# A change to a kernel

A Trainium2 kernel in raw Bass. Each change is traced through the code before it is run; then its result is given, and at the end why.

## The kernel

This version passes the check below.

~~~python
from contextlib import ExitStack
import concourse.bass as bass
from concourse import mybir
NF = 27
P = 128
ONE_HOT = (11, 12, 14, 15, 18, 19, 24, 25)
def dlrm_tower(nc, dense_ctx, ids, tables, w_top1, b_top1, w_top2, b_top2, w_top3, out):
    fp32 = mybir.dt.float32
    fp32r = mybir.dt.float32r
    fp16 = mybir.dt.float16
    u32 = mybir.dt.uint32
    ACT = mybir.ActivationFunctionType
    ALU = mybir.AluOpType
    B, ND = dense_ctx.shape
    D = tables[0].shape[1]
    H1, H2 = w_top1.shape[1], w_top2.shape[1]
    CH = B // P
    PAD = 32
    NS = P // PAD
    NG = P // NS
    STEP = 8
    NSTEP = NG // STEP
    QF = 4
    GATHERED = [f for f in range(NF) if f not in ONE_HOT]
    BATCHES = [GATHERED[i:i + QF] for i in range(0, len(GATHERED), QF)]
    NB = len(BATCHES)
    NT = len(ONE_HOT)
    V = tables[ONE_HOT[0]].shape[0]
    KT = 8
    VP = V // KT
    VP16 = VP // 16 * 16
    RING = 8
    EARLY = NB
    NK = (NF - 1) // 2
    PITCH = NF + NK
    KC = 3
    NR = NF // KC
    NP = NR * NK
    SPARE = P - NP
    DENSE = [range(0, SPARE), range(SPARE, ND), range(ND, ND)]
    KROWS = [NP + len(r) for r in DENSE]
    O1, O2 = H1 // P, H2 // P
    def runs(features):
        found = []
        for i, f in enumerate(features):
            if found and f == found[-1][1] + found[-1][2]:
                found[-1][2] += 1
            else:
                found.append([i, f, 1])
        return found
    def pair_row(n, m):
        return n * NF - n * (n + 1) // 2 + (m - n - 1)
    def w1_pieces():
        for n in range(NF - 1):
            count = min(NK, NF - 1 - n)
            yield pair_row(n, n + 1), count, n // NR, NK * (n % NR), 1
        for m in range(NK):
            for c in range(KC):
                lo, hi = max(m + NF - NK, c * NR), min(NF, (c + 1) * NR)
                if lo < hi:
                    k = m + NF - 1 - lo
                    yield pair_row(m, lo), hi - lo, c, NK * (lo - c * NR) + k, NK - 1
        for c, r in enumerate(DENSE):
            if len(r):
                yield NF * (NF - 1) // 2 + r.start, len(r), c, NP, 1
    W1_PIECES = list(w1_pieces())
    ctx = ExitStack()
    with ctx:
        def sb(name, shape, dt=fp32):
            return ctx.enter_context(nc.sbuf_tensor(name, shape, dt))
        def ps(name, shape):
            return ctx.enter_context(nc.psum_tensor(name, shape, fp32))
        def sem(name):
            return ctx.enter_context(nc.semaphore(name))
        ids_sb = sb("ids_sb", [P, CH, NF], u32)
        rows = [sb(f"rows{i}", [P, len(GATHERED), D]) for i in range(2)]
        rows_t = sb("rows_t", [D, CH, NG, NS, PAD])
        table = [sb(f"table{i}", [VP, KT, D]) for i in range(3)]
        table_hi = [sb(f"table_hi{i}", [VP, KT, D], fp32r) for i in range(3)]
        table_lo = [sb(f"table_lo{i}", [VP, KT, D], fp32r) for i in range(2)]
        one_hot = sb("one_hot", [VP, RING, B], fp32r)
        id_less_row = sb("id_less_row", [VP, NT, B], fp16)
        ids_f = sb("ids_f", [P, CH, NT])
        ids_t = sb("ids_t", [NT, B], fp16)
        pick = sb("pick", [NT, NT], fp16)
        first_row = sb("first_row", [P, 1])
        dots = sb("dots", [P, NF, NG])
        sym = sb("sym", [P, PAD, PITCH])
        pairs = sb("pairs", [P, NF, NK])
        z_t = sb("z_t", [P, CH, KC, P])
        h1 = sb("h1", [P, O1, P])
        h2 = sb("h2", [P, O2, P])
        y_sb = sb("y_sb", [P, CH])
        w1_sb = sb("w1_sb", [P, KC, H1])
        w2_sb = sb("w2_sb", [P, O1, H2])
        w3_sb = sb("w3_sb", [P, O2])
        b1_sb = sb("b1_sb", [P, O1])
        b2_sb = sb("b2_sb", [P, O2])
        dense_sb = sb("dense_sb", [P, CH, ND])
        dense_t = sb("dense_t", [ND, CH, P])
        ident = sb("ident", [P, P])
        ps_t = [ps(f"ps_t{i}", [P, QF, P]) for i in range(2)]
        ps_g = [ps(f"ps_g{i}", [P, STEP, P]) for i in range(2)]
        ps_rows = [ps_g[0][:, 0:4, :], ps_g[0][:, 4:8, :]]
        ps_ids = [ps_g[1][:, 0:4, :], ps_g[1][:, 4:8, :]]
        ps_act = ps("ps_act", [P, 4, P])
        ps_dve = ps("ps_dve", [P, 4, P])
        def mlp_banks(c):
            return (ps_act, ps_dve) if c < CH - 1 else (ps_g[0][:, 0:4, :], ps_g[0][:, 4:8, :])
        def ps_z(c):
            first, second = mlp_banks(c)
            return first[0:NP, 0:1, :], second[0:NP, 0:KC - 1, :]
        def ps_h(c, k, outputs):
            return mlp_banks(c)[k // (outputs // 2)][:, k % (outputs // 2), :]
        def ps_y(c):
            return mlp_banks(c)[0][:, 3, 0:1]
        Z_CHUNKS = [range(0, 1), range(1, KC)]
        Z_AT = NB - 2
        pads = rows_t[:, :, :, :, NF:PAD].rearrange("d c g s f -> d c (g s) f")
        sym_pairs = sym[:].rearrange("p n m -> p (n m)")[:, 1:1 + NF * (PITCH + 1)].rearrange(
            "p (n k) -> p n k", k=PITCH + 1)[:, :, 0:NK]
        ids_loaded = sem("ids_loaded")
        gathered = [[sem(f"gathered{i}_{q}") for q in range(NB)] for i in range(2)]
        dense_loaded = sem("dense_loaded")
        w1_loaded = sem("w1_loaded")
        w23_loaded = sem("w23_loaded")
        biases_loaded = sem("biases_loaded")
        ident_cleared = sem("ident_cleared")
        ident_ready = sem("ident_ready")
        pads_ready = sem("pads_ready")
        dense_transposed = sem("dense_transposed")
        dense_copied = sem("dense_copied")
        dense_placed = sem("dense_placed")
        rows_transposed = sem("rows_transposed")
        ids_converted = sem("ids_converted")
        ids_transposed = sem("ids_transposed")
        ids_t_ready = sem("ids_t_ready")
        pick_ready = sem("pick_ready")
        first_row_ready = sem("first_row_ready")
        ids_spread = sem("ids_spread")
        id_less_row_ready = sem("id_less_row_ready")
        table_loaded = [sem(f"table_loaded{i}") for i in range(3)]
        hi_ready = sem("hi_ready")
        lo_ready = sem("lo_ready")
        one_hot_ready = sem("one_hot_ready")
        one_hot_used = sem("one_hot_used")
        looked_up_copied = sem("looked_up_copied")
        products_done = sem("products_done")
        dots_by_dve = sem("dots_by_dve")
        dots_by_act = sem("dots_by_act")
        sym_blocks = sem("sym_blocks")
        pairs_ready = sem("pairs_ready")
        columns_repeated = sem("columns_repeated")
        z_transposed = sem("z_transposed")
        z_first = sem("z_first")
        z_rest = sem("z_rest")
        rows_t_copied = sem("rows_t_copied")
        layer1_done = sem("layer1_done")
        h1_first = sem("h1_first")
        h1_second = sem("h1_second")
        layer2_done = sem("layer2_done")
        h2_by_act = sem("h2_by_act")
        h2_by_dve = sem("h2_by_dve")
        layer3_done = sem("layer3_done")
        y_copied = sem("y_copied")
        out_stored = sem("out_stored")
        block = ctx.enter_context(nc.Block())
        @block.sync
        def _(sp):
            sp.dma_start(ids_sb[:], ids.rearrange("(p c) f -> p c f", c=CH)).then_inc(ids_loaded, 16)
            pieces = list(W1_PIECES)
            def load_w1(count):
                for row, count, c, p0, step in [pieces.pop(0) for _ in range(min(count, len(pieces)))]:
                    sp.dma_start(w1_sb[p0:p0 + step * (count - 1) + 1:step, c, :],
                                 w_top1[row:row + count, :]).then_inc(w1_loaded, 16)
            for t, f in enumerate(ONE_HOT):
                if t >= 3:
                    sp.wait_ge(lo_ready, t - 2)
                rows_of = tables[f].rearrange("(p k) d -> p k d", k=KT)
                sp.dma_start(table[t % 3][0:VP16], rows_of[0:VP16]).then_inc(table_loaded[t % 3], 16)
                sp.dma_start(table[t % 3][VP16:VP], rows_of[VP16:VP]).then_inc(table_loaded[t % 3], 16)
                if t == 1:
                    sp.dma_start(dense_sb[:], dense_ctx.rearrange("(p c) f -> p c f", c=CH)).then_inc(dense_loaded, 16)
                if t >= 2:
                    load_w1(6)
            load_w1(len(pieces))
            sp.dma_start(w2_sb[:], w_top2.rearrange("(p k) n -> p k n", k=O1)).then_inc(w23_loaded, 16)
            sp.dma_start(w3_sb[:], w_top3.rearrange("(p k) o -> p (k o)", k=O2)).then_inc(w23_loaded, 16)
            sp.dma_start(b1_sb[:], b_top1.rearrange("(p k) -> p k", k=O1)).then_inc(biases_loaded, 16)
            sp.dma_start(b2_sb[:], b_top2.rearrange("(p k) -> p k", k=O2)).then_inc(biases_loaded, 16)
            sp.wait_ge(dense_copied, 1)
            for k, r in enumerate(DENSE):
                if len(r):
                    sp.dma_start(z_t[NP:NP + len(r), :, k, :],
                                 dense_t[r.start:r.stop, :, :]).then_inc(dense_placed, 16)
            sp.wait_ge(y_copied, CH)
            sp.dma_start(out.rearrange("(p c) o -> p (c o)", c=CH), y_sb[:]).then_inc(out_stored, 16)
            sp.wait_ge(out_stored, 16)
        @block.gpsimd
        def _(pool):
            nc.gpsimd.memset(ident[:], 0.0).then_inc(ident_cleared, 1)
            pool.wait_ge(ident_cleared, 1)
            nc.gpsimd.affine_select(out=ident[:], in_=ident[:], compare_op=ALU.not_equal, fill=1.0, base=0,
                                    pattern=[[-1, P]], channel_multiplier=1).then_inc(ident_ready, 1)
            nc.gpsimd.iota(first_row[:], pattern=[[0, 1]], base=0, channel_multiplier=-KT,
                           allow_small_or_imprecise_dtypes=True).then_inc(first_row_ready, 1)
            nc.gpsimd.memset(pads[:, CH // 2:CH], 0.0).then_inc(pads_ready, 1)
            pool.wait_ge(ids_loaded, 16)
            for c in range(CH):
                for q, fs in enumerate(BATCHES):
                    if c >= 2:
                        pool.wait_ge(rows_transposed, NB * (c - 2) + q + 1)
                    for i, f in enumerate(fs):
                        nc.gpsimd.indirect_dma_start(
                            out=rows[c % 2][:, QF * q + i, :], out_offset=None, in_=tables[f],
                            in_offset=bass.IndirectOffsetOnAxis(ap=ids_sb[:, c, f:f + 1], axis=0),
                        ).then_inc(gathered[c % 2][q], 16)
        def copy_dots(copy, c, j, s):
            q = slice(PAD * s, PAD * (s + 1))
            return copy(dots[q, :, STEP * j:STEP * (j + 1)].rearrange("n m g -> n g m"),
                        ps_g[(NSTEP * c + j) % 2][q, :, NF * s:NF * (s + 1)])
        def repeat_columns(copy):
            return copy(sym[:, NF - NK:NF, NF:PITCH], sym[:, NF - NK:NF, 0:NK])
        @block.scalar
        def _(act):
            copy = nc.scalar.copy
            def copy_z(c):
                act.wait_ge(z_transposed, 2 * c + 1)
                copy(z_t[0:NP, c, 0:1, :], ps_z(c)[0]).then_inc(z_first, 1)
            def relu1(c):
                if c == 0:
                    act.wait_ge(biases_loaded, 32)
                act.wait_ge(layer1_done, 2 * c + 1)
                for k in range(0, O1 // 2):
                    last = nc.scalar.activation(h1[:, k, :], ps_h(c, k, O1), ACT.Relu, bias=b1_sb[:, k:k + 1])
                last.then_inc(h1_first, 1)
            def relu2(c):
                act.wait_ge(layer2_done, 2 * c + 1)
                for k in range(0, O2 // 2):
                    last = nc.scalar.activation(h2[:, k, :], ps_h(c, k, O2), ACT.Relu, bias=b2_sb[:, k:k + 1])
                last.then_inc(h2_by_act, 1)
            def copy_y(c):
                act.wait_ge(layer3_done, c + 1)
                copy(y_sb[:, c:c + 1], ps_y(c)).then_inc(y_copied, 1)
            def split_hi(t):
                act.wait_ge(table_loaded[t % 3], 32 * (t // 3 + 1))
                if t >= 3:
                    act.wait_ge(one_hot_used, KT * (t - 2))
                copy(table_hi[t % 3][:], table[t % 3][:]).then_inc(hi_ready, 1)
            def subtract_first_row(t):
                act.wait_ge(ids_spread, t + 1)
                nc.scalar.activation(id_less_row[:, t, :], ps_ids[t % 2][0:VP].rearrange("p c b -> p (c b)"),
                                     ACT.Identity, bias=first_row[0:VP, 0:1]).then_inc(id_less_row_ready, 1)
            def copy_looked_up(t):
                act.wait_ge(one_hot_used, KT * (t + 1))
                copy(rows_t[:, :, :, :, ONE_HOT[t]].rearrange("d c g s -> d c s g"),
                     ps_rows[t % 2].rearrange("d c (s g) -> d c s g", s=NS)).then_inc(looked_up_copied, 1)
            def copy_rows_t(b):
                c, q = divmod(b, NB)
                act.wait_ge(rows_transposed, b + 1)
                for i, f, n in runs(BATCHES[q]):
                    last = copy(rows_t[:, c, :, :, f:f + n].rearrange("d g s f -> d f s g"),
                                ps_t[b % 2][:, i:i + n, :].rearrange("d f (s g) -> d f s g", s=NS))
                last.then_inc(rows_t_copied, 1)
            act.wait_ge(ids_transposed, 1)
            copy(ids_t[:], ps_t[0][0:NT, :, :].rearrange("t c p -> t (c p)")).then_inc(ids_t_ready, 1)
            act.wait_ge(first_row_ready, 1)
            split_hi(0)
            subtract_first_row(0)
            subtract_first_row(1)
            split_hi(1)
            for t in range(NT):
                if t + 2 < NT:
                    subtract_first_row(t + 2)
                    split_hi(t + 2)
                copy_looked_up(t)
                if 1 <= t <= EARLY:
                    copy_rows_t(t - 1)
            for c in range(CH):
                for q in range(NB):
                    if q == Z_AT and c > 0:
                        copy_z(c - 1)
                    if q == NB - 1 and c > 0:
                        relu1(c - 1)
                    if NB * c + q >= EARLY:
                        copy_rows_t(NB * c + q)
                    if q == 1 and c > 1:
                        copy_y(c - 2)
                if c > 0:
                    act.wait_ge(sym_blocks, c)
                for j in range(NSTEP):
                    act.wait_ge(products_done, NSTEP * c + j + 1)
                    for s in range(0, NS // 2):
                        last = copy_dots(copy, c, j, s)
                    last.then_inc(dots_by_act, 1)
                if c == CH - 1:
                    act.wait_ge(sym_blocks, c + 1)
                    repeat_columns(copy).then_inc(columns_repeated, 1)
                if c > 0:
                    relu2(c - 1)
            copy_z(CH - 1)
            copy_y(CH - 2)
            relu1(CH - 1)
            relu2(CH - 1)
            copy_y(CH - 1)
        @block.vector
        def _(dve):
            copy = nc.vector.tensor_copy
            def copy_z(c):
                dve.wait_ge(z_transposed, 2 * c + 2)
                copy(z_t[0:NP, c, 1:KC, :], ps_z(c)[1]).then_inc(z_rest, 1)
            def relu1(c):
                if c == 0:
                    dve.wait_ge(biases_loaded, 32)
                dve.wait_ge(layer1_done, 2 * c + 2)
                for k in range(O1 // 2, O1):
                    last = nc.vector.tensor_scalar(h1[:, k, :], ps_h(c, k, O1), b1_sb[:, k:k + 1], 0.0,
                                                   ALU.add, ALU.max)
                last.then_inc(h1_second, 1)
            def relu2(c):
                dve.wait_ge(layer2_done, 2 * c + 2)
                for k in range(O2 // 2, O2):
                    last = nc.vector.tensor_scalar(h2[:, k, :], ps_h(c, k, O2), b2_sb[:, k:k + 1], 0.0,
                                                   ALU.add, ALU.max)
                last.then_inc(h2_by_dve, 1)
            nc.vector.memset(pads[:, 0:CH // 2], 0.0).then_inc(pads_ready, 1)
            dve.wait_ge(ident_ready, 1)
            copy(pick[:], ident[0:NT, 0:NT]).then_inc(pick_ready, 1)
            dve.wait_ge(ids_loaded, 16)
            for i, f, n in runs(ONE_HOT):
                last = copy(ids_f[:, :, i:i + n], ids_sb[:, :, f:f + n])
            last.then_inc(ids_converted, 1)
            for t in range(NT):
                dve.wait_ge(hi_ready, t + 1)
                dve.wait_ge(table_loaded[t % 3], 32 * (t // 3 + 1))
                if t >= 2:
                    dve.wait_ge(one_hot_used, KT * (t - 1))
                nc.vector.tensor_tensor(table_lo[t % 2][:], table[t % 3][:], table_hi[t % 3][:].bitcast(fp32),
                                        ALU.subtract).then_inc(lo_ready, 1)
                dve.wait_ge(id_less_row_ready, t + 1)
                for k in range(KT):
                    i = KT * t + k
                    if i >= RING:
                        dve.wait_ge(one_hot_used, i - RING + 1)
                    nc.vector.tensor_scalar(one_hot[:, i % RING, :], id_less_row[:, t, :], float(k), None,
                                            ALU.is_equal).then_inc(one_hot_ready, 1)
                if t == 1:
                    dve.wait_ge(dense_transposed, 1)
                    copy(dense_t[:], ps_dve[0:ND, :, :]).then_inc(dense_copied, 1)
            for c in range(CH):
                if c > 0:
                    copy_z(c - 1)
                    relu1(c - 1)
                for j in range(NSTEP):
                    dve.wait_ge(products_done, NSTEP * c + j + 1)
                    for s in range(NS // 2, NS):
                        last = copy_dots(copy, c, j, s)
                    last.then_inc(dots_by_dve, 1)
                dve.wait_ge(dots_by_dve, NSTEP * (c + 1))
                dve.wait_ge(dots_by_act, NSTEP * (c + 1))
                nc.vector.transpose(sym[:].rearrange("p n m -> p m n")[:, 0:NF, :], dots[:]).then_inc(sym_blocks, 1)
                dve.wait_ge(sym_blocks, c + 1)
                if c > 0:
                    dve.wait_ge(z_transposed, 2 * c)
                if c < CH - 1:
                    repeat_columns(copy).then_inc(columns_repeated, 1)
                copy(pairs[:, 0:NF - NK, :], sym_pairs[:, 0:NF - NK, :])
                dve.wait_ge(columns_repeated, c + 1)
                copy(pairs[:, NF - NK:NF, :], sym_pairs[:, NF - NK:NF, :]).then_inc(pairs_ready, 1)
                if c > 0:
                    relu2(c - 1)
            copy_z(CH - 1)
            relu1(CH - 1)
            relu2(CH - 1)
        @block.tensor
        def _(pe):
            def spread_ids(t):
                if t >= 2:
                    pe.wait_ge(id_less_row_ready, t - 1)
                nc.tensor.matmul(ps_ids[t % 2].rearrange("p c b -> p (c b)"), pick[:, t:t + 1].to_broadcast([NT, P]), ids_t[:],
                                 start=True, stop=True).then_inc(ids_spread, 1)
            def look_up(t):
                pe.wait_ge(hi_ready, t + 1)
                pe.wait_ge(lo_ready, t + 1)
                if t >= 2:
                    pe.wait_ge(looked_up_copied, t - 1)
                bank = ps_rows[t % 2].rearrange("d c b -> d (c b)")
                for k in range(KT):
                    i = KT * t + k
                    pe.wait_ge(one_hot_ready, i + 1)
                    nc.tensor.matmul(bank, table_hi[t % 3][:, k, :], one_hot[:, i % RING, :],
                                     start=(k == 0), stop=False)
                    last = nc.tensor.matmul(bank, table_lo[t % 2][:, k, :], one_hot[:, i % RING, :],
                                            start=False, stop=(k == KT - 1))
                    last.then_inc(one_hot_used, 1)
            def transpose_rows(b):
                c, q = divmod(b, NB)
                pe.wait_ge(gathered[c % 2][q], 16 * len(BATCHES[q]) * (c // 2 + 1))
                if b >= 2:
                    pe.wait_ge(rows_t_copied, b - 1)
                for i in range(len(BATCHES[q])):
                    last = nc.tensor.transpose(ps_t[b % 2][:, i, :], rows[c % 2][:, QF * q + i, :], ident[:])
                last.then_inc(rows_transposed, 1)
            def multiply_rows(c):
                pe.wait_ge(rows_t_copied, NB * (c + 1))
                if c == 0:
                    pe.wait_ge(looked_up_copied, NT)
                    pe.wait_ge(pads_ready, 2)
                for j in range(NSTEP):
                    t = NSTEP * c + j
                    if t >= 2:
                        pe.wait_ge(dots_by_act, t - 1)
                        pe.wait_ge(dots_by_dve, t - 1)
                    for i in range(STEP):
                        g = STEP * j + i
                        last = nc.tensor.matmul(ps_g[t % 2][:, i, 0:NS * NF],
                                                rows_t[:, c, g, :, :].rearrange("d s f -> d (s f)"),
                                                rows_t[:, c, g, :, 0:NF], start=True, stop=True)
                    last.then_inc(products_done, 1)
            def transpose_pairs(c):
                pe.wait_ge(pairs_ready, c + 1)
                if 0 < c < CH - 1:
                    pe.wait_ge(y_copied, c)
                for bank, ks in zip(ps_z(c), Z_CHUNKS):
                    for j, k in enumerate(ks):
                        last = nc.tensor.transpose(bank[:, j, :],
                                                   pairs[:, NR * k:NR * (k + 1), :].rearrange("p n k -> p (n k)"),
                                                   ident[:])
                    last.then_inc(z_transposed, 1)
            def layer1(c, half):
                if half == 0:
                    if c == 0:
                        pe.wait_ge(dense_copied, 1)
                        pe.wait_ge(dense_placed, 32)
                        pe.wait_ge(w1_loaded, 16 * len(W1_PIECES))
                for o in range(O1 // 2 * half, O1 // 2 * (half + 1)):
                    for k in range(KC):
                        if o == 0 and k == 0:
                            pe.wait_ge(z_first, c + 1)
                        if o == 0 and k == 1:
                            pe.wait_ge(z_rest, c + 1)
                        K = KROWS[k]
                        last = nc.tensor.matmul(ps_h(c, o, O1), w1_sb[0:K, k, o:H1:O1], z_t[0:K, c, k, :],
                                                start=(k == 0), stop=(k == KC - 1))
                last.then_inc(layer1_done, 1)
            def layer2(c):
                if c == 0:
                    pe.wait_ge(w23_loaded, 32)
                pe.wait_ge(h1_first, c + 1)
                for o in range(O2):
                    for k in range(O1):
                        if (o, k) == (0, O1 // 2):
                            pe.wait_ge(h1_second, c + 1)
                        last = nc.tensor.matmul(ps_h(c, o, O2), w2_sb[:, k, o:H2:O2], h1[:, k, :],
                                                start=(k == 0), stop=(k == O1 - 1))
                    last.then_inc(layer2_done, 1)
            def layer3(c):
                for k in range(O2):
                    pe.wait_ge(h2_by_dve if k else h2_by_act, c + 1)
                    last = nc.tensor.matmul(ps_y(c), h2[:, k, :], w3_sb[:, k:k + 1],
                                            start=(k == 0), stop=(k == O2 - 1))
                last.then_inc(layer3_done, 1)
            pe.wait_ge(ident_ready, 1)
            pe.wait_ge(ids_converted, 1)
            for c in range(CH):
                last = nc.tensor.transpose(ps_t[0][0:NT, c, :], ids_f[:, c, :], ident[:])
            last.then_inc(ids_transposed, 1)
            pe.wait_ge(ids_t_ready, 1)
            pe.wait_ge(pick_ready, 1)
            spread_ids(0)
            spread_ids(1)
            pe.wait_ge(dense_loaded, 16)
            for c in range(CH):
                last = nc.tensor.transpose(ps_dve[0:ND, c, :], dense_sb[:, c, :], ident[:])
            last.then_inc(dense_transposed, 1)
            for t in range(NT):
                look_up(t)
                if t + 2 < NT:
                    spread_ids(t + 2)
                if 1 <= t <= EARLY:
                    transpose_rows(t - 1)
            for c in range(CH):
                for q in range(NB):
                    if q == Z_AT and c > 0:
                        transpose_pairs(c - 1)
                    if q == NB - 1 and c > 0:
                        layer1(c - 1, 0)
                    if NB * c + q >= EARLY:
                        transpose_rows(NB * c + q)
                    if q == 1 and c > 1:
                        layer3(c - 2)
                if c > 0:
                    layer1(c - 1, 1)
                multiply_rows(c)
                if c > 0:
                    layer2(c - 1)
            transpose_pairs(CH - 1)
            layer3(CH - 2)
            layer1(CH - 1, 0)
            layer1(CH - 1, 1)
            layer2(CH - 1)
            layer3(CH - 1)
def kernel(**inputs):
    import numpy as np
    import concourse.bacc as bacc
    from concourse.bass_utils import run_bass_kernel_spmd
    nc = bacc.Bacc("TRN2", target_bir_lowering=False, num_devices=1)
    arrays, aps = {}, {}
    for name, value in inputs.items():
        a = np.ascontiguousarray(value)
        arrays[f"in_{name}"] = a.view(np.uint32) if name == "ids" else a
        aps[name] = nc.dram_tensor(f"in_{name}", a.shape, mybir.dt.from_np(arrays[f"in_{name}"].dtype),
                                   kind="ExternalInput").ap()
    out = nc.dram_tensor("out", (inputs["dense_ctx"].shape[0], 1), mybir.dt.float32, kind="ExternalOutput").ap()
    dlrm_tower(nc, aps["dense_ctx"], aps["ids"], [aps[f"tbl_{f}"] for f in range(NF)],
               aps["W_top1"], aps["b_top1"], aps["W_top2"], aps["b_top2"], aps["W_top3"], out)
    return run_bass_kernel_spmd(nc, [arrays], core_ids=[0]).results[0]["out"]
~~~

## The check

Each version is built for the chip and then run in the instruction-level simulator with its race detector on. The run must end, and the outputs must be finite and agree with the reference within bounds. A version can fail by a data race, a semaphore race, a deadlock, NaN or inf, wrong values, a read of memory that it has not written, or a refusal by the build. The simulator fills memory that was never written with NaN and refuses most reads of bytes that still belong to an earlier tile. The race detector takes semaphore waits and drains, with what follows from them, as order. Queue order serves between TensorE's matmuls and transposes, except in the row-tile case below; on another engine it does not order a compute instruction's write after an earlier compute instruction's read, whatever the distance. It also counts as data races, when nothing orders them, two engines on one PSUM bank and 32-partition quadrant, reads included; two matmuls from different row tiles of one tiling mode into one bank and quadrant; and two Pool instructions in which different Q7 cores both read or both write the same 16 partitions, the cores being counted from each operand's start partition. A wait on an engine's compute instruction covers its earlier compute instructions. Most reads of SBUF or PSUM bytes last written under another tensor's name are refused, padding included.

## Change 1, to the kernel above

~~~diff
--- before.py
+++ after.py
@@ -3,7 +3,8 @@
 from concourse import mybir
 NF = 27
 P = 128
-ONE_HOT = (11, 12, 14, 15, 18, 19, 24, 25)
+ONE_HOT = (11, 12, 14, 15, 18, 19, 24, 25, 10)
+FIRST_CHUNK = {10: 2}
 def dlrm_tower(nc, dense_ctx, ids, tables, w_top1, b_top1, w_top2, b_top2, w_top3, out):
     fp32 = mybir.dt.float32
     fp32r = mybir.dt.float32r
@@ -18,19 +19,22 @@
     PAD = 32
     NS = P // PAD
     NG = P // NS
+    LIVE = P - PAD + NF
     STEP = 8
     NSTEP = NG // STEP
     QF = 4
-    GATHERED = [f for f in range(NF) if f not in ONE_HOT]
-    BATCHES = [GATHERED[i:i + QF] for i in range(0, len(GATHERED), QF)]
-    NB = len(BATCHES)
     NT = len(ONE_HOT)
+    FROM = [FIRST_CHUNK.get(f, 0) for f in ONE_HOT]
+    GATHERED = [[f for f in range(NF) if f not in ONE_HOT or c < FIRST_CHUNK.get(f, 0)] for c in range(CH)]
+    BATCHES = [[fs[i:i + QF] for i in range(0, len(fs), QF)] for fs in GATHERED]
+    NB = len(BATCHES[0])
     V = tables[ONE_HOT[0]].shape[0]
     KT = 8
     VP = V // KT
     VP16 = VP // 16 * 16
+    WARM = (4, 2, 2)
     RING = 8
-    EARLY = NB
+    EARLY = 2 * NB
     NK = (NF - 1) // 2
     PITCH = NF + NK
     KC = 3
@@ -73,7 +77,7 @@
         def sem(name):
             return ctx.enter_context(nc.semaphore(name))
         ids_sb = sb("ids_sb", [P, CH, NF], u32)
-        rows = [sb(f"rows{i}", [P, len(GATHERED), D]) for i in range(2)]
+        rows = [sb(f"rows{i}", [P, len(GATHERED[0]), D]) for i in range(2)]
         rows_t = sb("rows_t", [D, CH, NG, NS, PAD])
         table = [sb(f"table{i}", [VP, KT, D]) for i in range(3)]
         table_hi = [sb(f"table_hi{i}", [VP, KT, D], fp32r) for i in range(3)]
@@ -99,6 +103,7 @@
         dense_sb = sb("dense_sb", [P, CH, ND])
         dense_t = sb("dense_t", [ND, CH, P])
         ident = sb("ident", [P, P])
+        nothing = sb("nothing", [P, 512], mybir.dt.bfloat16)
         ps_t = [ps(f"ps_t{i}", [P, QF, P]) for i in range(2)]
         ps_g = [ps(f"ps_g{i}", [P, STEP, P]) for i in range(2)]
         ps_rows = [ps_g[0][:, 0:4, :], ps_g[0][:, 4:8, :]]
@@ -127,7 +132,9 @@
         biases_loaded = sem("biases_loaded")
         ident_cleared = sem("ident_cleared")
         ident_ready = sem("ident_ready")
+        nothing_ready = sem("nothing_ready")
         pads_ready = sem("pads_ready")
+        dots_cleared = sem("dots_cleared")
         dense_transposed = sem("dense_transposed")
         dense_copied = sem("dense_copied")
         dense_placed = sem("dense_placed")
@@ -207,7 +214,7 @@
             nc.gpsimd.memset(pads[:, CH // 2:CH], 0.0).then_inc(pads_ready, 1)
             pool.wait_ge(ids_loaded, 16)
             for c in range(CH):
-                for q, fs in enumerate(BATCHES):
+                for q, fs in enumerate(BATCHES[c]):
                     if c >= 2:
                         pool.wait_ge(rows_transposed, NB * (c - 2) + q + 1)
                     for i, f in enumerate(fs):
@@ -216,7 +223,7 @@
                             in_offset=bass.IndirectOffsetOnAxis(ap=ids_sb[:, c, f:f + 1], axis=0),
                         ).then_inc(gathered[c % 2][q], 16)
         def copy_dots(copy, c, j, s):
-            q = slice(PAD * s, PAD * (s + 1))
+            q = slice(PAD * s, PAD * s + NF)
             return copy(dots[q, :, STEP * j:STEP * (j + 1)].rearrange("n m g -> n g m"),
                         ps_g[(NSTEP * c + j) % 2][q, :, NF * s:NF * (s + 1)])
         def repeat_columns(copy):
@@ -234,6 +241,11 @@
                 for k in range(0, O1 // 2):
                     last = nc.scalar.activation(h1[:, k, :], ps_h(c, k, O1), ACT.Relu, bias=b1_sb[:, k:k + 1])
                 last.then_inc(h1_first, 1)
+            def relu1_second(c):
+                act.wait_ge(layer1_done, 2 * c + 2)
+                for k in range(O1 // 2, O1):
+                    last = nc.scalar.activation(h1[:, k, :], ps_h(c, k, O1), ACT.Relu, bias=b1_sb[:, k:k + 1])
+                last.then_inc(h1_second, 1)
             def relu2(c):
                 act.wait_ge(layer2_done, 2 * c + 1)
                 for k in range(0, O2 // 2):
@@ -249,16 +261,17 @@
                 copy(table_hi[t % 3][:], table[t % 3][:]).then_inc(hi_ready, 1)
             def subtract_first_row(t):
                 act.wait_ge(ids_spread, t + 1)
-                nc.scalar.activation(id_less_row[:, t, :], ps_ids[t % 2][0:VP].rearrange("p c b -> p (c b)"),
+                nc.scalar.activation(id_less_row[:, t, P * FROM[t]:],
+                                     ps_ids[t % 2][0:VP, FROM[t]:, :].rearrange("p c b -> p (c b)"),
                                      ACT.Identity, bias=first_row[0:VP, 0:1]).then_inc(id_less_row_ready, 1)
             def copy_looked_up(t):
                 act.wait_ge(one_hot_used, KT * (t + 1))
-                copy(rows_t[:, :, :, :, ONE_HOT[t]].rearrange("d c g s -> d c s g"),
-                     ps_rows[t % 2].rearrange("d c (s g) -> d c s g", s=NS)).then_inc(looked_up_copied, 1)
+                copy(rows_t[:, FROM[t]:, :, :, ONE_HOT[t]].rearrange("d c g s -> d c s g"),
+                     ps_rows[t % 2][:, FROM[t]:, :].rearrange("d c (s g) -> d c s g", s=NS)).then_inc(looked_up_copied, 1)
             def copy_rows_t(b):
                 c, q = divmod(b, NB)
                 act.wait_ge(rows_transposed, b + 1)
-                for i, f, n in runs(BATCHES[q]):
+                for i, f, n in runs(BATCHES[c][q]):
                     last = copy(rows_t[:, c, :, :, f:f + n].rearrange("d g s f -> d f s g"),
                                 ps_t[b % 2][:, i:i + n, :].rearrange("d f (s g) -> d f s g", s=NS))
                 last.then_inc(rows_t_copied, 1)
@@ -274,35 +287,63 @@
                     subtract_first_row(t + 2)
                     split_hi(t + 2)
                 copy_looked_up(t)
-                if 1 <= t <= EARLY:
+                if t >= 1:
                     copy_rows_t(t - 1)
-            for c in range(CH):
-                for q in range(NB):
-                    if q == Z_AT and c > 0:
-                        copy_z(c - 1)
-                    if q == NB - 1 and c > 0:
-                        relu1(c - 1)
-                    if NB * c + q >= EARLY:
-                        copy_rows_t(NB * c + q)
-                    if q == 1 and c > 1:
-                        copy_y(c - 2)
-                if c > 0:
+            def dots_step(c, j):
+                if c > 0 and j == 0:
                     act.wait_ge(sym_blocks, c)
-                for j in range(NSTEP):
-                    act.wait_ge(products_done, NSTEP * c + j + 1)
-                    for s in range(0, NS // 2):
-                        last = copy_dots(copy, c, j, s)
-                    last.then_inc(dots_by_act, 1)
-                if c == CH - 1:
-                    act.wait_ge(sym_blocks, c + 1)
-                    repeat_columns(copy).then_inc(columns_repeated, 1)
-                if c > 0:
-                    relu2(c - 1)
-            copy_z(CH - 1)
-            copy_y(CH - 2)
-            relu1(CH - 1)
-            relu2(CH - 1)
-            copy_y(CH - 1)
+                if (c, j) == (0, 0):
+                    act.wait_ge(dots_cleared, 1)
+                act.wait_ge(products_done, NSTEP * c + j + 1)
+                for s in range(0, NS // 2):
+                    last = copy_dots(copy, c, j, s)
+                last.then_inc(dots_by_act, 1)
+            for b in range(NT - 1, 2 * NB - 1):
+                copy_rows_t(b)
+            dots_step(0, 0)
+            dots_step(0, 1)
+            copy_rows_t(2 * NB - 1)
+            dots_step(0, 2)
+            dots_step(0, 3)
+            dots_step(1, 0)
+            dots_step(1, 1)
+            copy_z(0)
+            dots_step(1, 2)
+            relu1(0)
+            copy_rows_t(2 * NB)
+            dots_step(1, 3)
+            copy_rows_t(2 * NB + 1)
+            copy_rows_t(2 * NB + 2)
+            relu2(0)
+            copy_rows_t(2 * NB + 3)
+            copy_y(0)
+            copy_rows_t(2 * NB + 4)
+            copy_z(1)
+            dots_step(2, 0)
+            copy_rows_t(3 * NB)
+            dots_step(2, 1)
+            relu1(1)
+            dots_step(2, 2)
+            copy_rows_t(3 * NB + 1)
+            dots_step(2, 3)
+            copy_rows_t(3 * NB + 2)
+            relu2(1)
+            copy_z(2)
+            copy_rows_t(3 * NB + 3)
+            relu1(2)
+            copy_rows_t(3 * NB + 4)
+            copy_y(1)
+            for j in range(NSTEP):
+                dots_step(3, j)
+            relu1_second(2)
+            act.wait_ge(sym_blocks, CH)
+            repeat_columns(copy).then_inc(columns_repeated, 1)
+            copy_z(3)
+            relu1(3)
+            relu2(2)
+            relu2(3)
+            copy_y(2)
+            copy_y(3)
         @block.vector
         def _(dve):
             copy = nc.vector.tensor_copy
@@ -323,6 +364,8 @@
                     last = nc.vector.tensor_scalar(h2[:, k, :], ps_h(c, k, O2), b2_sb[:, k:k + 1], 0.0,
                                                    ALU.add, ALU.max)
                 last.then_inc(h2_by_dve, 1)
+            nc.vector.memset(nothing[:], 0.0).then_inc(nothing_ready, 1)
+            nc.vector.memset(dots[:], 0.0).then_inc(dots_cleared, 1)
             nc.vector.memset(pads[:, 0:CH // 2], 0.0).then_inc(pads_ready, 1)
             dve.wait_ge(ident_ready, 1)
             copy(pick[:], ident[0:NT, 0:NT]).then_inc(pick_ready, 1)
@@ -342,20 +385,19 @@
                     i = KT * t + k
                     if i >= RING:
                         dve.wait_ge(one_hot_used, i - RING + 1)
-                    nc.vector.tensor_scalar(one_hot[:, i % RING, :], id_less_row[:, t, :], float(k), None,
+                    nc.vector.tensor_scalar(one_hot[:, i % RING, P * FROM[t]:], id_less_row[:, t, P * FROM[t]:], float(k), None,
                                             ALU.is_equal).then_inc(one_hot_ready, 1)
                 if t == 1:
                     dve.wait_ge(dense_transposed, 1)
                     copy(dense_t[:], ps_dve[0:ND, :, :]).then_inc(dense_copied, 1)
-            for c in range(CH):
-                if c > 0:
-                    copy_z(c - 1)
-                    relu1(c - 1)
-                for j in range(NSTEP):
-                    dve.wait_ge(products_done, NSTEP * c + j + 1)
-                    for s in range(NS // 2, NS):
-                        last = copy_dots(copy, c, j, s)
-                    last.then_inc(dots_by_dve, 1)
+            def dots_step(c, j):
+                if (c, j) == (0, 0):
+                    dve.wait_ge(dots_cleared, 1)
+                dve.wait_ge(products_done, NSTEP * c + j + 1)
+                for s in range(NS // 2, NS):
+                    last = copy_dots(copy, c, j, s)
+                last.then_inc(dots_by_dve, 1)
+            def pick_pairs(c):
                 dve.wait_ge(dots_by_dve, NSTEP * (c + 1))
                 dve.wait_ge(dots_by_act, NSTEP * (c + 1))
                 nc.vector.transpose(sym[:].rearrange("p n m -> p m n")[:, 0:NF, :], dots[:]).then_inc(sym_blocks, 1)
@@ -367,56 +409,79 @@
                 copy(pairs[:, 0:NF - NK, :], sym_pairs[:, 0:NF - NK, :])
                 dve.wait_ge(columns_repeated, c + 1)
                 copy(pairs[:, NF - NK:NF, :], sym_pairs[:, NF - NK:NF, :]).then_inc(pairs_ready, 1)
-                if c > 0:
-                    relu2(c - 1)
-            copy_z(CH - 1)
-            relu1(CH - 1)
-            relu2(CH - 1)
+            for j in range(NSTEP):
+                dots_step(0, j)
+            pick_pairs(0)
+            dots_step(1, 0)
+            dots_step(1, 1)
+            copy_z(0)
+            dots_step(1, 2)
+            relu1(0)
+            dots_step(1, 3)
+            pick_pairs(1)
+            relu2(0)
+            copy_z(1)
+            dots_step(2, 0)
+            dots_step(2, 1)
+            dots_step(2, 2)
+            relu1(1)
+            dots_step(2, 3)
+            pick_pairs(2)
+            relu2(1)
+            copy_z(2)
+            for j in range(NSTEP):
+                dots_step(3, j)
+            pick_pairs(3)
+            copy_z(3)
+            relu1(3)
+            relu2(2)
+            relu2(3)
         @block.tensor
         def _(pe):
             def spread_ids(t):
                 if t >= 2:
                     pe.wait_ge(id_less_row_ready, t - 1)
-                nc.tensor.matmul(ps_ids[t % 2].rearrange("p c b -> p (c b)"), pick[:, t:t + 1].to_broadcast([NT, P]), ids_t[:],
+                nc.tensor.matmul(ps_ids[t % 2][:, FROM[t]:, :].rearrange("p c b -> p (c b)"),
+                                 pick[:, t:t + 1].to_broadcast([NT, P]), ids_t[:, P * FROM[t]:],
                                  start=True, stop=True).then_inc(ids_spread, 1)
             def look_up(t):
                 pe.wait_ge(hi_ready, t + 1)
                 pe.wait_ge(lo_ready, t + 1)
                 if t >= 2:
                     pe.wait_ge(looked_up_copied, t - 1)
-                bank = ps_rows[t % 2].rearrange("d c b -> d (c b)")
+                bank = ps_rows[t % 2][:, FROM[t]:, :].rearrange("d c b -> d (c b)")
                 for k in range(KT):
                     i = KT * t + k
                     pe.wait_ge(one_hot_ready, i + 1)
-                    nc.tensor.matmul(bank, table_hi[t % 3][:, k, :], one_hot[:, i % RING, :],
+                    nc.tensor.matmul(bank, table_hi[t % 3][:, k, :], one_hot[:, i % RING, P * FROM[t]:],
                                      start=(k == 0), stop=False)
-                    last = nc.tensor.matmul(bank, table_lo[t % 2][:, k, :], one_hot[:, i % RING, :],
+                    last = nc.tensor.matmul(bank, table_lo[t % 2][:, k, :], one_hot[:, i % RING, P * FROM[t]:],
                                             start=False, stop=(k == KT - 1))
                     last.then_inc(one_hot_used, 1)
             def transpose_rows(b):
                 c, q = divmod(b, NB)
-                pe.wait_ge(gathered[c % 2][q], 16 * len(BATCHES[q]) * (c // 2 + 1))
+                pe.wait_ge(gathered[c % 2][q], 16 * sum(len(BATCHES[e][q]) for e in range(c % 2, c + 1, 2)))
                 if b >= 2:
                     pe.wait_ge(rows_t_copied, b - 1)
-                for i in range(len(BATCHES[q])):
+                for i in range(len(BATCHES[c][q])):
                     last = nc.tensor.transpose(ps_t[b % 2][:, i, :], rows[c % 2][:, QF * q + i, :], ident[:])
                 last.then_inc(rows_transposed, 1)
-            def multiply_rows(c):
-                pe.wait_ge(rows_t_copied, NB * (c + 1))
-                if c == 0:
-                    pe.wait_ge(looked_up_copied, NT)
-                    pe.wait_ge(pads_ready, 2)
-                for j in range(NSTEP):
-                    t = NSTEP * c + j
-                    if t >= 2:
-                        pe.wait_ge(dots_by_act, t - 1)
-                        pe.wait_ge(dots_by_dve, t - 1)
-                    for i in range(STEP):
-                        g = STEP * j + i
-                        last = nc.tensor.matmul(ps_g[t % 2][:, i, 0:NS * NF],
-                                                rows_t[:, c, g, :, :].rearrange("d s f -> d (s f)"),
-                                                rows_t[:, c, g, :, 0:NF], start=True, stop=True)
-                    last.then_inc(products_done, 1)
+            def multiply_rows(c, j):
+                if j == 0:
+                    pe.wait_ge(rows_t_copied, NB * (c + 1))
+                    if c == 0:
+                        pe.wait_ge(looked_up_copied, NT)
+                        pe.wait_ge(pads_ready, 2)
+                t = NSTEP * c + j
+                if t >= 2:
+                    pe.wait_ge(dots_by_act, t - 1)
+                    pe.wait_ge(dots_by_dve, t - 1)
+                for i in range(STEP):
+                    g = STEP * j + i
+                    last = nc.tensor.matmul(ps_g[t % 2][0:LIVE, i, 0:NS * NF],
+                                            rows_t[:, c, g, :, :].rearrange("d s f -> d (s f)")[:, 0:LIVE],
+                                            rows_t[:, c, g, :, 0:NF], start=True, stop=True)
+                last.then_inc(products_done, 1)
             def transpose_pairs(c):
                 pe.wait_ge(pairs_ready, c + 1)
                 if 0 < c < CH - 1:
@@ -443,17 +508,16 @@
                         last = nc.tensor.matmul(ps_h(c, o, O1), w1_sb[0:K, k, o:H1:O1], z_t[0:K, c, k, :],
                                                 start=(k == 0), stop=(k == KC - 1))
                 last.then_inc(layer1_done, 1)
-            def layer2(c):
+            def layer2(c, o):
                 if c == 0:
                     pe.wait_ge(w23_loaded, 32)
                 pe.wait_ge(h1_first, c + 1)
-                for o in range(O2):
-                    for k in range(O1):
-                        if (o, k) == (0, O1 // 2):
-                            pe.wait_ge(h1_second, c + 1)
-                        last = nc.tensor.matmul(ps_h(c, o, O2), w2_sb[:, k, o:H2:O2], h1[:, k, :],
-                                                start=(k == 0), stop=(k == O1 - 1))
-                    last.then_inc(layer2_done, 1)
+                for k in range(O1):
+                    if k == O1 // 2:
+                        pe.wait_ge(h1_second, c + 1)
+                    last = nc.tensor.matmul(ps_h(c, o, O2), w2_sb[:, k, o:H2:O2], h1[:, k, :],
+                                            start=(k == 0), stop=(k == O1 - 1))
+                last.then_inc(layer2_done, 1)
             def layer3(c):
                 for k in range(O2):
                     pe.wait_ge(h2_by_dve if k else h2_by_act, c + 1)
@@ -461,10 +525,17 @@
                                             start=(k == 0), stop=(k == O2 - 1))
                 last.then_inc(layer3_done, 1)
             pe.wait_ge(ident_ready, 1)
+            def keep_busy(count):
+                for _ in range(count):
+                    nc.tensor.matmul(ps_g[0][:, 0:4, :].rearrange("p c b -> p (c b)"), nothing[:, 0:P], nothing[:],
+                                     start=True, stop=True)
+            pe.wait_ge(nothing_ready, 1)
+            keep_busy(WARM[0])
             pe.wait_ge(ids_converted, 1)
             for c in range(CH):
                 last = nc.tensor.transpose(ps_t[0][0:NT, c, :], ids_f[:, c, :], ident[:])
             last.then_inc(ids_transposed, 1)
+            keep_busy(WARM[1])
             pe.wait_ge(ids_t_ready, 1)
             pe.wait_ge(pick_ready, 1)
             spread_ids(0)
@@ -473,33 +544,64 @@
             for c in range(CH):
                 last = nc.tensor.transpose(ps_dve[0:ND, c, :], dense_sb[:, c, :], ident[:])
             last.then_inc(dense_transposed, 1)
+            keep_busy(WARM[2])
             for t in range(NT):
                 look_up(t)
                 if t + 2 < NT:
                     spread_ids(t + 2)
-                if 1 <= t <= EARLY:
+                if t >= 1:
                     transpose_rows(t - 1)
-            for c in range(CH):
-                for q in range(NB):
-                    if q == Z_AT and c > 0:
-                        transpose_pairs(c - 1)
-                    if q == NB - 1 and c > 0:
-                        layer1(c - 1, 0)
-                    if NB * c + q >= EARLY:
-                        transpose_rows(NB * c + q)
-                    if q == 1 and c > 1:
-                        layer3(c - 2)
-                if c > 0:
-                    layer1(c - 1, 1)
-                multiply_rows(c)
-                if c > 0:
-                    layer2(c - 1)
-            transpose_pairs(CH - 1)
-            layer3(CH - 2)
-            layer1(CH - 1, 0)
-            layer1(CH - 1, 1)
-            layer2(CH - 1)
-            layer3(CH - 1)
+            for b in range(NT - 1, 2 * NB - 1):
+                transpose_rows(b)
+            multiply_rows(0, 0)
+            multiply_rows(0, 1)
+            transpose_rows(2 * NB - 1)
+            multiply_rows(0, 2)
+            multiply_rows(0, 3)
+            multiply_rows(1, 0)
+            multiply_rows(1, 1)
+            transpose_pairs(0)
+            multiply_rows(1, 2)
+            layer1(0, 0)
+            transpose_rows(2 * NB)
+            layer1(0, 1)
+            multiply_rows(1, 3)
+            transpose_rows(2 * NB + 1)
+            transpose_rows(2 * NB + 2)
+            layer2(0, 0)
+            layer2(0, 1)
+            transpose_rows(2 * NB + 3)
+            layer3(0)
+            transpose_rows(2 * NB + 4)
+            transpose_pairs(1)
+            multiply_rows(2, 0)
+            transpose_rows(3 * NB)
+            multiply_rows(2, 1)
+            layer1(1, 0)
+            multiply_rows(2, 2)
+            layer1(1, 1)
+            transpose_rows(3 * NB + 1)
+            multiply_rows(2, 3)
+            transpose_rows(3 * NB + 2)
+            layer2(1, 0)
+            layer2(1, 1)
+            transpose_pairs(2)
+            transpose_rows(3 * NB + 3)
+            layer1(2, 0)
+            transpose_rows(3 * NB + 4)
+            layer3(1)
+            for j in range(NSTEP):
+                multiply_rows(3, j)
+            layer1(2, 1)
+            layer2(2, 0)
+            transpose_pairs(3)
+            layer1(3, 0)
+            layer1(3, 1)
+            layer2(2, 1)
+            layer2(3, 0)
+            layer2(3, 1)
+            layer3(2)
+            layer3(3)
 def kernel(**inputs):
     import numpy as np
     import concourse.bacc as bacc
~~~

### Trace

1. The hunks, in order.
- `ONE_HOT` gains feature 10 and `FIRST_CHUNK = {10: 2}`, so NT = 9.
- `LIVE` = 128-32+27 = 123. `GATHERED` and `BATCHES` become per chunk. `WARM` is new, and `EARLY` becomes 2*NB.
- `rows` is sized by `GATHERED[0]`. The SBUF tensor `nothing` and the semaphores `nothing_ready` and `dots_cleared` are new.
- Pool iterates `BATCHES[c]`. `copy_dots` takes 27 partitions per quadrant.
- ACT: adds `relu1_second`, slices from `FROM[t]`, and a hand-written schedule.
- DVE: two memsets, sliced one-hot, `dots_step`, `pick_pairs`, and a hand-written schedule.
- PE: sliced spread and look-up, summed gather waits, `multiply_rows(c, j)` with 123 columns, `layer2(c, o)`, `keep_busy` into the first bank of `ps_g[0]`, and a hand-written schedule.

2. Constants. `ps_t` and `ps_ids` hold four chunks per bank, the schedules name chunks 0 to 3, and the final `sp.wait_ge(y_copied, CH)` meets four `copy_y` calls, so CH = 4. Chunks 0 and 1 gather 19 features as 4,4,4,4,3. Chunks 2 and 3 gather 18 as 4,4,4,4,2. NB = 5 for each chunk, so `divmod(b, NB)` holds.

3. Gather counts. For c = 2, q = 4 the wait is 16*(3+2) = 80, and for q = 2 it is 16*(4+4) = 128. Chunk 2 gathers are issued only after `rows_transposed` shows chunk 0's same batch transposed, and that transpose waited for its own full count. No mixing of increments. PE runs b = 0..7 in the loop, then 8, 9, ..., 19 in order, and ACT copies in the same order.

4. Feature 10. Its rows for chunks 0 and 1 come through `copy_rows_t`, and for chunks 2 and 3 through `rows_t[:, FROM[t]:, ...]` at t = 8. The spread, the ids activation, the one-hot and both look-up matmuls cover columns 256..511 alike, so no unwritten column is read. `pick` and `ids_t` have 9 rows, and `runs(ONE_HOT)` yields a last entry [8, 10, 1]. Table slot 2 gets its third load at t = 8, matching the wait of 96. The shape of table 10 is not printed; the code treats it like the other tables.

5. Are rows 27..31 of each `dots` quadrant written before `transpose` reads them? `nc.vector.memset(dots[:], 0.0).then_inc(dots_cleared, 1)` writes them, and both engines wait on it in `dots_step(0, 0)`. The last quadrant reads PSUM partitions 96..122, exactly what `0:LIVE` writes. Closed.

6. `keep_busy` reads `nothing`, a bf16 SBUF tensor written by DVE, behind `nothing_ready`. Its output is 512 fp32, one bank. The next writer there is `look_up(0)` on the same engine, and ACT reads the bank only after `one_hot_used` reaches 8. Legal and ordered. Space growth is about 2 KiB (`nothing` and `id_less_row`), small.

7. Look-up loop on ACT and PE. At t = 8, PE does look_up(8), which needs `looked_up_copied` 7, then transpose_rows(7), which needs `rows_t_copied` 6. ACT has copied looked-up 6 in trip 6 and batch 5 in trip 6, which gives both values. It proceeds.

8. New schedule, chunk 0. `transpose_pairs(0)` needs `pairs_ready` 1; DVE reaches `pick_pairs(0)` after four dots steps, and ACT has done `dots_step(0, 3)`. multiply_rows(1, 2) has t = 6 and needs 5 dots steps, i.e. `dots_step(1, 0)`, already behind `sym_blocks` 1. `layer1(0, 0)` needs `z_first` 1, and ACT does `copy_z(0)` before `dots_step(1, 2)`. `layer2(0, *)`, then `layer3(0)`, then ACT's `copy_y(0)` give `y_copied` = 1.

9. Chunk 1. `transpose_pairs(1)` executes `pe.wait_ge(y_copied, c)` with c = 1. `layer3(0)` stands earlier on PE, and ACT's `copy_y(0)` needs only that and batch 13, transposed before it. Passes. multiply_rows(2, 0) needs `rows_t_copied` 15, met by `copy_rows_t(14)`. PE then runs transpose 15, multiply (2,1), layer1(1,0), multiply (2,2), layer1(1,1), transpose 16, multiply (2,3), transpose 17 and layer2(1, 0..1). ACT matches with dots (2,0), copy 15, dots (2,1), relu1(1), dots (2,2), copy 16, dots (2,3), copy 17, relu2(1). Each wait has its increment earlier on the peer.

10. Chunk 2. PE next issues `transpose_pairs(2)`. The function still holds
`if 0 < c < CH - 1:` / `pe.wait_ge(y_copied, c)`.
With c = 2 and CH = 4 the condition is true, so PE waits for `y_copied` ≥ 2. Who gives the second increment? Only `copy_y` increments it: `copy(y_sb[:, c:c + 1], ps_y(c)).then_inc(y_copied, 1)`. The second call on ACT is `copy_y(1)`, which does `act.wait_ge(layer3_done, 2)`. The second `layer3_done` comes from `layer3(1)`.
On PE the printed order is `transpose_pairs(2)`, `transpose_rows(3 * NB + 3)`, `layer1(2, 0)`, `transpose_rows(3 * NB + 4)`, `layer3(1)`. The increment therefore needs a PE instruction behind the wait on PE's own stream.

11. Could another route release it? ACT also stands before `copy_y(1)` at `copy_z(2)`, waiting for `z_transposed` 5, which `transpose_pairs(2)` itself supplies. `y_copied` stays at 1. In the old order `layer3(c - 2)` came at q = 1 and the pairs transpose at q = Z_AT = 3, so layer3(1) preceded transpose_pairs(2); the new list reverses them. DVE halts in `copy_z(2)` and SP at `y_copied` 4. The cycle holds on every schedule.

12. Later places. `h1` is a single buffer. PE issues `layer2(2, 1)`, which reads chunk 2's `h1`, after `layer1(3, 0)` and `layer1(3, 1)`, whose increments let ACT's and DVE's `relu1(3)` overwrite `h1`. ACT and DVE wait on nothing from `layer2(2, 1)` before that, so this is an unordered write against a read. It lies beyond the wait of step 10 and is never reached. For `h1_second`, which ACT increments for chunk 2 and DVE otherwise, `layer2(2, 0)` waits for 3 before `layer1(3, *)` is issued, so DVE's fourth increment is ordered.

13. Weighing. Two faults stand: PE waiting at `transpose_pairs(2)` for a copy that depends on its own later `layer3(1)`, and the `h1` overwrite further on. The first is certain and met first; nothing before it was found racing. The forecast is a deadlock.

Verdict before the run: it deadlocks (chance of passing: 2 in 100).

### Result

The version deadlocked.

~~~text
DeadlockException: Deadlock detected!
simulate(): machine quiescent with 28 timeline(s) still parked — deadlock:
  core 0 I-131: parked on SemWait { wait: SyncWait { sync_type: semaphore, id: 156, ant_name: Some("y_copied"), wait_mode: sem_ge_imm, wait_value: Some(4), wait_reg: None }, receive_overhead_ns: 0 }
  core 0 I-1467: parked on SemWait { wait: SyncWait { sync_type: semaphore, id: 156, ant_name: Some("y_copied"), wait_mode: sem_ge_imm, wait_value: Some(2), wait_reg: None }, receive_overhead_ns: 29 }
  core 0 I-1603: parked on SemWait { wait: SyncWait { sync_type: semaphore, id: 96, ant_name: Some("barrier_Pool_Activation_PE_DVE_SP_gather"), wait_mode: sem_ge_imm, wait_value: Some(4), wait_reg: None }, receive_overhead_ns: 8 }
  core 0 I-545: parked on SemWait { wait: SyncWait { sync_type: semaphore, id: 145, ant_name: Some("z_transposed"), wait_mode: sem_ge_imm, wait_value: Some(5), wait_reg: None }, receive_overhead_ns: 8 }
[cut]
~~~

## Trying a fix

Step 10 found it: I-1467 is `transpose_pairs(2)` wanting `y_copied` 2, I-545 ACT's `copy_z(2)` wanting `z_transposed` 5, I-131 SP's 4. Step 12's `h1` race is mended too, as is its twin: `relu2(3)` overwrites `h2` before `layer3(2)` reads it.

~~~diff
--- before.py
+++ after.py
@@ -329,9 +329,9 @@
             copy_rows_t(3 * NB + 2)
             relu2(1)
+            copy_y(1)
             copy_z(2)
             copy_rows_t(3 * NB + 3)
             relu1(2)
             copy_rows_t(3 * NB + 4)
-            copy_y(1)
             for j in range(NSTEP):
                 dots_step(3, j)
@@ -586,20 +586,20 @@
             layer2(1, 0)
             layer2(1, 1)
+            layer3(1)
             transpose_pairs(2)
             transpose_rows(3 * NB + 3)
             layer1(2, 0)
             transpose_rows(3 * NB + 4)
-            layer3(1)
             for j in range(NSTEP):
                 multiply_rows(3, j)
             layer1(2, 1)
             layer2(2, 0)
+            layer2(2, 1)
             transpose_pairs(3)
             layer1(3, 0)
             layer1(3, 1)
-            layer2(2, 1)
+            layer3(2)
             layer2(3, 0)
             layer2(3, 1)
-            layer3(2)
             layer3(3)
 def kernel(**inputs):
~~~

`layer3(1)` and `copy_y(1)` now precede `transpose_pairs(2)` and `copy_z(2)`, so `y_copied` reaches 2 and the `ps_act` read stays guarded. `relu1(3)` waits on `layer1(3, *)`, now behind `layer2(2, 1)`; `relu2(3)` waits on `layer2(3, *)`, now behind `layer3(2)`. Counts and space are unchanged. The remaining risk is a fault in the tail that the deadlock hid; a recount of its waits and banks finds none. Chance of passing: 88 in 100.

The patched version passed the check.

The pass confirms that the moved lines close the deadlock and leave no reported race in the tail; no chip ran the patched version. It is a cure. The try's "overwrites `h2` before `layer3(2)` reads it" should read "may overwrite". By the code, a wait for `layer3_done` 3 in both engines' `relu2(3)` would also protect `h2`, with `layer3(2)` left after `layer2(3, 1)`; that form was not run.

## Why change 1 failed

The deciding rule comes from the code: a wait cannot pass if its increment lies behind it in a closed cycle. Before the change, `layer3(c - 2)` and `copy_y(c - 2)` at `q == 1` preceded `Z_AT`. For `h1` and `h2` the rule is that a single buffer's next write must follow a wait that covers its last read. A chip would hang too (not run): the Trainium skill's page on debugging hangs lists unsatisfiable semaphore waits as a cause.

The trace in hindsight. The forecast before the run was right. Step 10 decided it, and step 11 closed ACT's side.

Step 13 is false in "Two faults stand": there are at least four. Behind the wait, PE issues `layer3(1)` after `layer1(2, 0)`, and it writes `ps_y(1)` in the bank of `ps_act` that ACT's `relu1(2)` reads. No wait orders the two, which the check counts as a data race on one PSUM bank. `relu2(3)` on ACT needs only `layer2_done` 7, and on DVE 8, while PE issues `layer3(2)` after `layer2(3, 1)`, so nothing orders that read of the single `h2` before the overwrite.

Step 12's `h1` hazard is real in the code though never reached. The patched version has none of these three hazards. `layer2(2, 1)` precedes `layer1(3, 0)`, and `layer3(2)` precedes `layer2(3, 0)`, so the waits of `relu1(3)` and `relu2(3)` cover those reads. `layer3(1)` now precedes `transpose_pairs(2)`, which waits for `copy_y(1)` before chunk 2 uses `ps_act`. Step 4 left table 10's shape open; the later pass settles that it builds and runs.

To carry over. When per-chunk loops are unrolled into hand-written engine schedules, trace each kept guard such as `y_copied` back through the other engine to its increment, and check that no link stands behind the guard. Then check that each single buffer's next write follows a wait that covers its last read, and that waits order any two engines' accesses to one PSUM bank and quadrant.
